# A change to a kernel

A Trainium2 kernel in raw Bass. Each change is traced through the code before it is run; then its result is given, and at the end why.

## The inputs

From the reference program:

~~~python
kernel_name = 'mk_adaln_attn_ffn_d1_seqx_r8_ba4d8b'
~~~

The reference program's inputs, by name, type and shape:

~~~text
x: float32 [8, 128, 512]
itok_B_0_23: int32 [8]
itok_B_4_50: int32 [8]
L0_cond_W: float32 [512, 512]
L0_cond_b: float32 [512]
L0_cond_lora_As: float32 [32, 512, 16]
L0_cond_lora_Bs: float32 [32, 16, 512]
L0_attn_scales_q: float32 [4, 4096]
L0_attn_scales_k: float32 [4, 1024]
L0_attn_scales_v: float32 [4, 1024]
L0_attn_scales_o: float32 [32, 512]
L0_attn_qw_q: int32 [512, 4096]
L0_attn_qw_k: int32 [512, 1024]
L0_attn_qw_v: int32 [512, 1024]
L0_attn_qw_o: int32 [4096, 512]
L0_cond2_A: float32 [64, 512, 16]
L0_cond2_B: float32 [64, 16, 512]
L0_ffn_gamma: float32 [512]
L0_ffn_beta: float32 [512]
L0_ffn_w1: float32 [512, 512]
L0_ffn_b1: float32 [512]
L0_ffn_w3: float32 [512, 512]
L0_ffn_b3: float32 [512]
~~~

## The kernel

This version passes the check below. Parts that the changes do not touch are left out, as marked.

~~~python
import concourse.bass as bass
from concourse import mybir
from contextlib import ExitStack
import numpy as np
F32 = mybir.dt.float32
F32R = mybir.dt.float32r
BF16 = mybir.dt.bfloat16
F16 = mybir.dt.float16
I32 = mybir.dt.int32
ALU = mybir.AluOpType
ACT = mybir.ActivationFunctionType
AX = mybir.AxisListType
P = 128
B = 8
D = 512
T = B * P
C = D // P
# ... lines 18 to 20 left out
HALF = T // 2
HB = B // 2
# ... lines 23 to 50 left out
def build(nc, x, ids_a, ids_b, W, bias, lora_a, lora_b, sc_q, sc_k, sc_v, sc_o, qw_q, qw_k, qw_v, qw_o,
# ... lines 52 to 54 left out
    with ctx:
        ctx.enter_context(nc.allow_non_contiguous_dma(reason="a bias of 512 values, one per partition"))
        def sb(name, shape, dt=F32):
            return ctx.enter_context(nc.sbuf_tensor(name, shape, dt))
        def sem(name):
            return ctx.enter_context(nc.semaphore(name))
# ... lines 61 to 71 left out
        accT = sb("accT", [P, C, T])
        h_hi = sb("h_hi", [P, C, T], F16)
# ... lines 74 to 86 left out
        v_now = sb("v_now", [P, B, P])
        raw_q = sb("raw_q", [P, 2, HALF])
        raw_k = sb("raw_k", [P, 2, HALF])
        raw_v = sb("raw_v", [P, 2, HALF])
        swap_q = sb("swap_q", [P, 2, HALF])
# ... lines 92 to 105 left out
        bias_gained = sb("bias_gained", [P, C])
# ... lines 107 to 112 left out
        unit, gain = sb("unit", [P, 1]), sb("gain", [P, 1])
# ... lines 114 to 121 left out
        WT = sb("WT", [P, C, D])
# ... lines 123 to 128 left out
        v_flat = v_now[:, :, :].rearrange("p b n -> p (b n)")
        eight = [stage[:, b, :] for b in range(4)] + [raw_v[:, 0, :], raw_v[:, 1, :], v_flat[:, 0:D], v_flat[:, D:2 * D]]
        x_nat = eight
        W_nat = [raw_q[:, 0, :], raw_q[:, 1, :], raw_k[:, 0, :], raw_k[:, 1, :]]
# ... lines 133 to 137 left out
        w_nat = [probs[:, i, j, :] for i in range(2) for j in range(2)] + [swap_q[:, 0, :], swap_q[:, 1, :], swap_k[:, 0, :], swap_k[:, 1, :]]
# ... lines 139 to 146 left out
        resid = [q_flat[:, b, :] for b in range(4)] + [WT[:, b, :] for b in range(4)]
        y_tmp, y_h, y_g = (raw_q, raw_k), rope_c, rope_s
        y_out = [t[:, f, :] for t in (probsT, swap_q, swap_k, probs[:, 1, :, :]) for f in range(2)]
# ... lines 150 to 158 left out
        pair = [ctx.enter_context(nc.psum_tensor(f"pair{n}", [P, 2, HALF], F32)) for n in range(3)]
        flow = [ctx.enter_context(nc.psum_tensor(f"flow{n}", [P, HALF], F32)) for n in range(2)]
        banks = [pair[n // 2][:, n % 2, :] for n in range(6)] + [flow[0][:, :], flow[1][:, :]]
# ... lines 162 to 170 left out
        consts_made, dve_own = sem("consts_made"), sem("dve_own")
        xT_done, xT_act, xT_dve = sem("xT_done"), sem("xT_act"), sem("xT_dve")
        WT_done, WT_dve, WT_act = sem("WT_done"), sem("WT_dve"), sem("WT_act")
        base_done = sem("base_done")
# ... lines 175 to 180 stand in the diff
        gain_made, scales_in_unit = sem("gain_made"), sem("scales_in_unit")
        ff_top, ff_rounded, ff_clipped = sem("ff_top"), sem("ff_rounded"), sem("ff_clipped")
        ffq_made, ffT_done, ffT_kept = sem("ffq_made"), sem("ffT_done"), sem("ffT_kept")
        diag_made, ffrow_done, ffrow_kept = sem("diag_made"), sem("ffrow_done"), sem("ffrow_kept")
        lowT_done, lowT_kept = sem("lowT_done"), sem("lowT_kept")
        early_proj, early_first, early_added = sem("early_proj"), sem("early_first"), sem("early_added")
        early_swap_q, early_swap_k = sem("early_swap_q"), sem("early_swap_k")
        early_cos, early_sin, early_scales = sem("early_cos"), sem("early_sin"), sem("early_scales")
        step_done, act_drained, dve_drained = sem("step_done"), sem("act_drained"), sem("dve_drained")
        swapped_q, swapped_k = sem("swapped_q"), sem("swapped_k")
# ... lines 191 to 194 left out
        vT_done, v_kept = sem("vT_done"), sem("v_kept")
# ... lines 196 to 219 left out
        Q, K, V, O, VALUES = "q", "k", "v", "o", "values"
        PERIOD = [[(Q, 0), (O, 1), (Q, 1), (Q, 2), (Q, 3), (K, 0), (O, 2), (O, 3), (K, 1), (O, 0)],
                  [(Q, 0), (O, 1), (Q, 1), (Q, 2), (Q, 3), (K, 2), (O, 2), (O, 3), (K, 3), (O, 0)],
                  [(Q, 0), (O, 1), (Q, 1), (Q, 2), (Q, 3), (V, 0), (O, 2), (V, 1), (O, 3), (V, 2), (O, 0)],
                  [(Q, 0), (O, 1), (Q, 1), (Q, 2), (V, 3), (Q, 3), (O, 2), (VALUES, 0), (O, 3), (O, 0)]]
        STEPS = [(h, s) for h in range(REP) for s in PERIOD[h]]
        SKIPPED = 3
        ADDED_BY_DMA = (O, 3)
        def present(h, s, first, last):
            if first and h == 0 and s[0] == O and s[1] > 0:
                return False
            return not (last and (s[0] in (K, V, VALUES) or s[0] == Q and h >= 2))
        def added_by_dma(h, s, last):
            return s == ADDED_BY_DMA and h % REP < REP - 1 and not (last and h >= 2)
        def by_act(h, s, last):
            return s[0] != O and s[1] == 0 or added_by_dma(h, s, last)
# ... lines 236 to 243 stand in the diff
            return at % 3 if at < len(STEPS) - 1 else 2
        ACT_GROUP = sum(by_act(h, s, False) for h, s in STEPS)
        DVE_GROUP = len(STEPS) - ACT_GROUP
        def steps_by(g, h, s, first, last):
            if h < 0:
                return len(STEPS) * g - SKIPPED - len(PERIOD[h]) + PERIOD[h].index(s) + 1
            done = [t for t in STEPS if present(*t, first, last)].index((h, s)) + 1
            return done if first else len(STEPS) * g + (done - SKIPPED)
        def drains_by(g, h, s, first, last):
# ... lines 253 to 255 left out
            if h < 0:
                later = [t for t in PERIOD[h][PERIOD[h].index(s) + 1:] if by_act(h, t, False) == act]
                return group * g - (skipped + len(later))
            mine = [t for t in STEPS if present(*t, first, last) and by_act(*t, last) == act]
            done = mine.index((h, s)) + 1
# ... lines 261 to 263 left out
        def before_on_pair(h, s, first, last):
            here = [t for t in STEPS if present(*t, first, last)]
            earlier = [t for t in here[:here.index((h, s))] if pair_of(*t, last, first) == pair_of(h, s, last, first)]
# ... lines 267 to 270 left out
            return [(t[0] - REP, t[1]) for t in STEPS if pair_of(*t) == pair_of(h, s, last)][-1]
        STEPS_LOOP = steps_by(NKV - 1, REP - 1, (O, 0), False, True)
        DRAINS_LOOP = drains_by(NKV - 1, REP - 1, (O, 0), False, True)
        Q_PAIRS = [pair[2], pair[1], pair[0], pair[2]]
        V_PAIRS = [pair[1], pair[0], pair[2], pair[1]]
# ... lines 276 to 295 left out
        def score_bank(f, last_head):
            return pair[2][:, f, :] if last_head else flow[f][:, :]
# ... lines 298 to 303 left out
            if not isinstance(n, int) or n > 0:
                eng.wait_ge(s, n)
        half = [slice(0, HALF), slice(HALF, T)]
# ... lines 307 to 312 stand in the diff
            return WT_dve, c + 1 - sum(k < c for k in W_BY_ACT)
        def early_bank(u, j):
            return banks[(j % 2, j, (j + 2) % 4)[(u == 2, u < 2, u == 3).index(True)]]
        def raw(kind):
            return {K: raw_k, V: raw_v}.get(kind, raw_q)
        def early_home(kind, f):
            return raw_v[:, 1, :] if kind == Q and f else raw(kind)[:, f, :]
        def flat(ap):
            return ap.rearrange("p f n -> p (f n)")
        def scale_slot(kind, n=0):
            return {K: 2, V: 3}.get(kind, n % 2)
        def seq(b):
            return slice(b * P, (b + 1) * P)
        def per_seq(ap):
            return ap.rearrange("p (b n) -> p b n", b=HB)
# ... lines 328 to 331 left out
        def _(sp):
            for m, chosen in enumerate((ids_a, ids_b)):
                sp.dma_start(ids[0:1, m, :], chosen.unsqueeze(0)).then_inc(d_ids, 16)
            for c in range(C):
                sp.dma_start(W_nat[c], W[seq(c), :]).then_inc(d_w[c], 16)
            sp.wait_ge(d_ids, 32)
            for b in range(B):
                ia = sp.value_load(ids[0:1, 0, b:b + 1], min_val=0, max_val=lora_a.shape[0] - 1)
                sp.dma_start(lA[:, :, lora_place(b)],
                             lora_a[bass.ds(ia, 1), :, :].rearrange("a (c p) r -> p (a c) r", p=P)).then_inc(d_la, 16)
                sp.dma_start(lB[lora_place(b), :],
                             lora_b[bass.ds(ia, 1), :, :].rearrange("a r o -> (a r) o")).then_inc(d_la, 16)
            def load_kv(g):
                wait(sp, wk_made, g)
                wait(sp, wv_made, g)
                for j, (w, landed) in enumerate(((qw_k, d_wk), (qw_v, d_wv))):
                    sp.dma_start(wkv_i[:, j, :, :], w[:, bass.ds(g * P, P)].rearrange("(c p) n -> p c n", p=P)).then_inc(landed, 16)
            def load_q(g):
                wait(sp, wq_made, REP * g)
                sp.dma_start(wq_i[:, :, :], qw_q[:, bass.ds(g * REP * P, REP * P)].rearrange("(c p) n -> p c n", p=P)).then_inc(d_wq, 16)
            def load_output(g, h):
                m = REP * g + h
                wait(sp, wo_made, m - 1)
                sp.dma_start(wo_i[:, h % 2, :], qw_o[bass.ds(m * P, P), :]).then_inc(d_wo[h % 2], 16)
            load_kv(0)
            load_q(0)
            for b in range(B):
                ib = sp.value_load(ids[0:1, 1, b:b + 1], min_val=0, max_val=low_a.shape[0] - 1)
                sp.dma_start(nA[:, :, b * R:(b + 1) * R],
                             low_a[bass.ds(ib, 1), :, :].rearrange("a (c p) r -> p (a c) r", p=P)).then_inc(d_na, 16)
                sp.dma_start(nB[b * R:(b + 1) * R, :],
# ... lines 363 to 365 left out
            def swap_half(kind, u, f, *before):
                into, done = (swap_k, early_swap_k) if kind == K else (swap_q, early_swap_q)
                for w in before:
                    sp.wait_ge(*w)
                sp.wait_ge(early_added, 3 * u + 3)
                for a, b in ((0, P // 2), (P // 2, 0)):
                    sp.dma_start(into[a:a + P // 2, f, :], early_home(kind, f)[b:b + P // 2, :]).then_inc(done, 16)
            def swap(into, source, done):
                for a, b in ((0, P // 2), (P // 2, 0)):
# ... lines 375 to 389 stand in the diff
                    if h == 1 and not last:
                        load_q(g + 1)
                        if loads:
                            load_kv(g + 2)
                    if present(h, (Q, 3), first, last):
                        sp.wait_ge(dve_drained, drains_by(g, h, (Q, 3), first, last))
                        wait(sp, q_sin, 2 * n + 2)
                        swap(swap_q, raw_q, swapped_q)
                    if h == 1 and not last:
                        sp.wait_ge(dve_drained, drains_by(g, h, (K, 3), first, last))
                        sp.wait_ge(k_roped, 2 * g + 2)
                        swap(swap_k, raw_k, swapped_k)
# ... lines 402 to 404 left out
            with sp.Fori(1, NKV - 2) as g:
# ... lines 406 to 408 left out
            for b in range(B):
                if b < LATE_OUT:
                    sp.wait_ge(out_made, b + 1)
                else:
                    sp.wait_ge(out_late, b - LATE_OUT + 1)
                sp.dma_start(out[LOW_ORDER[b], :, :], y_out[b]).then_inc(d_out[b % 2], 16)
            for s in d_out:
                sp.wait_ge(s, 16 * (B // 2))
        @block.gpsimd
        def _(pool):
# ... lines 419 to 426 left out
            pool.dma_start(bias_col[:, :], bias.rearrange("(c p) -> p c", p=P)).then_inc(d_bias, 16)
# ... lines 428 to 433 left out
            def early_part(table, source, into, f, done):
                pool.tensor_tensor(per_seq(into[:, f, :]), per_seq(source), on_each_seq(table), ALU.mult).then_inc(done, 1)
            def early_add(count, f, target, parts, done):
                pool.wait_ge(early_cos, count)
                pool.wait_ge(early_sin, count)
                pool.tensor_tensor(target[:, half[f]], parts[0][:, f, :], parts[1][:, f, :], ALU.add).then_inc(done, 1)
            pool.wait_ge(early_added, 3)
# ... lines 441 to 443 left out
            early_part(sin, swap_k[:, 0, :], swap_k, 0, early_sin)
            early_add(1, 0, kT, (k_turned, swap_k), k_roped)
            pool.wait_ge(early_added, 6)
            early_part(cos, early_home(Q, 0), rope_c, 0, early_cos)
            pool.wait_ge(early_swap_q, 32)
            early_part(sin, swap_q[:, 0, :], rope_s, 0, early_sin)
            pool.wait_ge(strips_done, 2 * C * HB)
            early_add(2, 0, qT[:, 0, :], (rope_c, rope_s), q_roped)
            pool.wait_ge(early_added, 9)
            early_part(cos, raw_k[:, 1, :], k_turned, 1, early_cos)
            pool.wait_ge(early_added, 12)
# ... lines 455 to 464 left out
            def body(g, first, last):
                for h in range(REP):
                    n = REP * g + h
                    ahead = not (last and h == 3)
                    def q_part(table, source, into, ready, done, f):
                        pool.wait_ge(*ready)
                        wait(pool, q_roped, 2 * n + f + 1)
                        pool.tensor_tensor(per_seq(into[:, f, :]), per_seq(source[:, f, :]), on_each_seq(table), ALU.mult).then_inc(done, 1)
                    def q_cosine(f):
                        ready = (early_added, 15) if first and h == 0 else (dve_drained, drains_by(g, h - 1, (Q, 3), first, last))
# ... lines 475 to 477 left out
                    def q_add(f):
                        pool.wait_ge(q_cos, 2 * n + f + 1)
                        pool.wait_ge(q_sin, 2 * n + f + 1)
                        pool.tensor_tensor(qT[:, (h + 1) % 2, half[f]], rope_c[:, f, :], rope_s[:, f, :], ALU.add).then_inc(q_roped, 1)
                    def k_cosine(f):
                        pool.wait_ge(swapped_k, 32 * g + 32)
                        pool.tensor_tensor(per_seq(raw_k[:, f, :]), per_seq(raw_k[:, f, :]), on_each_seq(cos), ALU.mult).then_inc(k_cos, 1)
                    def k_sine(f):
                        pool.wait_ge(swapped_k, 32 * g + 32)
                        pool.tensor_tensor(per_seq(swap_k[:, f, :]), per_seq(swap_k[:, f, :]), on_each_seq(sin), ALU.mult).then_inc(k_sin, 1)
                    def k_add(f):
# ... lines 489 to 491 left out
                        pool.tensor_tensor(kT[:, half[f]], raw_k[:, f, :], swap_k[:, f, :], ALU.add).then_inc(k_roped, 1)
                    def add_part(late):
# ... lines 494 to 496 left out
                        pool.dma_start(accT[:, c, :], part_out[:, :], accum_op=ALU.add).then_inc(d_added, 16)
# ... lines 498 to 566 left out
        def _(act):
# ... lines 568 to 571 left out
            def load_ff(k):
                act.dma_start(w_nat[k], (w1, w3)[k // C][seq(k % C), :]).then_inc(d_ff[k], 16)
            act.wait_ge(d_const, 16)
            act.activation(std[:, 0:1], ident[:, 0:1], ACT.Exp).then_inc(table_set, 1)
            def keep_x(b, bank):
                act.wait_ge(xT_done, b + 1)
                act.activation(accT[:, :, seq(b)], bank.rearrange("p (c n) -> p c n", c=C), ACT.Copy).then_inc(xT_act, 1)
            def keep_W(c):
                act.wait_ge(WT_done, c + 1)
                act.activation(WT[:, :, seq(c)], banks[4 + c].rearrange("p (c n) -> p c n", c=C), ACT.Copy).then_inc(WT_act, 1)
# ... lines 582 to 586 left out
            def keep_weights(k):
                m, oc = k // C, k % C
                act.wait_ge(ffT_done, k // 2 + 1)
                act.activation(ffT[:, m, :, oc * P:(oc + 2) * P].rearrange("p c (k n) -> p c k n", k=2),
                               banks[7 - k // 2 % 2].bitcast(BF16).rearrange("p (k c n) -> p c k n", k=2, c=C),
                               ACT.Copy).then_inc(ffT_kept, 1)
            def keep_upper(k):
                f, c = k // C, k % C
                act.wait_ge(strips_done, C * (HB * f + HB - 1) + c + 1)
                if f:
                    act.wait_ge(lo_made, c + 1)
                if k == 2 * C - 1:
# ... lines 599 to 604 stand in the diff
                m, c = k // C, k % C
                act.wait_ge(ff_top, k + 1)
                act.activation(w_nat[k], w_nat[k], ACT.Identity, bias=magic, scale=ff_inv[:, m, c:c + 1]).then_inc(ff_rounded, 1)
            def take_weights(k):
                act.wait_ge(ff_clipped, k + 1)
                act.activation(w_rounded[k], w_nat[k], ACT.Copy, bias=-HALF_MAGIC).then_inc(ffq_made, 1)
# ... lines 611 to 617 left out
            def dequant(dst, src, made):
                act.activation(dst, src, ACT.Copy, bias=-ZERO).then_inc(made, 1)
            def dequant_kv(g, j):
                landed, made = ((d_wk, wk_made), (d_wv, wv_made))[j]
                act.wait_ge(landed, 16 * g + 16)
                dequant(wkv[:, j, :, :], wkv_i[:, j, :, :], made)
# ... lines 624 to 626 left out
            def early(kind, u, f, n=0):
                act.wait_ge(early_proj, 4 * u + 1)
                act.activation(early_home(kind, f), early_bank(u, 0), ACT.Copy,
                               scale=sc_now[:, scale_slot(kind, n), 0:1]).then_inc(early_first, 1)
            def early_wide(kind, u, into, n=0):
                act.wait_ge(early_proj, 4 * u + 1)
                act.activation(flat(raw(kind)[:, :, :]), flat(into[:, :, :]), ACT.Copy,
                               scale=sc_now[:, scale_slot(kind, n), 0:1]).then_inc(early_first, 1)
            def exps(n, f, bank):
                act.wait_ge(negmax_done, 2 * n + f + 1)
                for b in range(HB):
                    e = act.activation(probs[:, 0, f, seq(b)], bank[:, seq(b)], ACT.Exp,
                                       bias=negmax[:, f, b:b + 1], accum_out=rowsum[:, f, b:b + 1])
# ... lines 640 to 649 left out
            dequant_kv(0, 0)
# ... lines 651 to 655 left out
            early(K, 0, 0)
            keep_weights(4)
            keep_weights(6)
            dequant_kv(0, 1)
            dequant_q(0, 1)
            early(Q, 1, 0)
            for k in range(C, 2 * C):
                keep_upper(k)
            early(K, 2, 1)
            for m in range(2):
                act.wait_ge(ffrow_done, m + 1)
                act.activation(ff_row[:, m, :], banks[2 + m], ACT.Copy).then_inc(ffrow_kept, 1)
            early(Q, 3, 1)
            act.wait_ge(early_cos, 2)
            act.wait_ge(early_swap_q, 32)
            early_wide(Q, 4, Q_PAIRS[0], n=1)
            exps(0, 0, score_bank(0, False))
            act.wait_ge(early_cos, 4)
            act.wait_ge(early_swap_q, 64)
            early_wide(V, 5, V_PAIRS[0])
            dequant_q(0, 2)
            act.wait_ge(lowT_done, 1)
# ... lines 678 to 687 stand in the diff
                    def drain_first(kind, n):
                        act.wait_ge(step_done, steps_by(g, h, (kind, 0), first, last))
                        act.activation(flat(raw(kind)[:, :, :]), flat(pair[pair_of(h, (kind, 0), last)][:, :, :]), ACT.Copy,
                                       scale=sc_now[:, scale_slot(kind, h), 0:1]).then_inc(act_drained, 1)
                    def keep_turned(f):
                        act.wait_ge(probsT_done, 2 * n + f + 1)
                        act.activation(probsT[:, f, :], flow[f][:, :], ACT.Copy).then_inc(probsT_kept, 1)
                    def normalise(f):
                        act.wait_ge(inv_done, 2 * n + f + 1)
                        for b in range(HB):
                            e = act.activation(probs[:, 0, f, seq(b)], probs[:, 0, f, seq(b)], ACT.Copy, scale=rowinv[:, f, b:b + 1])
                        e.then_inc(probs_done[f], 1)
                    def keep_values():
                        act.wait_ge(step_done, steps_by(g, h, (VALUES, 0), first, last))
                        act.activation(v_flat, flat(pair[pair_of(h, (VALUES, 0))][:, :, :]), ACT.Copy).then_inc(act_drained, 1)
                    def seed_mask(f):
# ... lines 704 to 706 left out
                        act.activation(per_seq(flow[f][:, :]), on_each_seq(tri), ACT.Copy).then_inc(mask_seeded, 1)
                    def keep_upper_context(f):
                        act.wait_ge(pv_done, 2 * n + f + 1)
                        act.activation(ctx_hi[:, h % 2, half[f]], flow[f][:, :], ACT.Copy,
                                       scale=ctx_gain[:, 0:1]).then_inc(ctx_kept, 1)
                    def part_output():
                        _, c = ADDED_BY_DMA
                        if not present(h, (O, c), first, last) or not added_by_dma(h, (O, c), last):
# ... lines 715 to 718 left out
                        act.activation(part_out[:, :], flat(pair[pair_of(h, (O, c), last, first)][:, :, :]), ACT.Copy,
                                       scale=so_now[:, (h - 1) % 2, c:c + 1]).then_inc(act_drained, 1)
                    def drain_query():
                        act.wait_ge(q_scale_set, n + 1)
                        act.wait_ge(q_cos, 2 * n + 2)
                        act.wait_ge(swapped_q, 32 * n + 32)
                        drain_first(Q, n + 2)
# ... lines 726 to 731 left out
                        exps(n, 0, score_bank(0, last and h == 3))
                    if h < 2 and not last and not (first and h == 0):
                        dequant_kv(g + 1, h)
# ... lines 735 to 742 stand in the diff
                    if not (last and h >= 2):
                        normalise(1)
                        keep_upper_context(0)
# ... lines 746 to 749 left out
                    if h == 0 and not last:
                        act.wait_ge(k_scale_set, g + 1)
                        act.wait_ge(k_roped, 2 * g + 2)
                        drain_first(K, g + 1)
# ... lines 754 to 759 left out
                    if h == 3 and not last:
                        keep_values()
                    part_output()
                    seed_mask(1)
                    if h < REP - 1 and present(h + 1, (Q, 0), False, last) or h == REP - 1 and not last:
# ... lines 765 to 767 left out
            act.activation(low_sum[:, 1:2], low_sum[:, 0:1], ACT.Copy, scale=-1.0 / D).then_inc(low_mean, 1)
            act.wait_ge(low_mean, 1)
            act.activation(low_aT[:, :], low_aT[:, :], ACT.Identity, bias=low_sum[:, 1:2]).then_inc(low_centred, 1)
            act.activation(std[:, 0:1], ident[:, 0:1], ACT.Sqrt).then_inc(table_set, 1)
            act.wait_ge(d_rows, 64)
            for c in range(C):
                act.wait_ge(lowh_done, HB * (c + 1))
                act.activation(accT[:, c, :], accT[:, c, :], ACT.Identity, bias=b3_col[:, c:c + 1]).then_inc(b3_added, 1)
# ... lines 776 to 781 left out
            def keep_residual(b):
                act.wait_ge(resT_done, b + 1)
                act.activation(resid[b], RESID[b], ACT.Copy).then_inc(res_kept, 1)
            def keep_yT(m, b):
                act.wait_ge(yT_done[m], b + 1)
                act.activation(y_qT[:, m, b % 2, :, :], turned_rows(m, b).rearrange("p (c n) -> p c n", c=C),
                               ACT.Copy, bias=-HALF_ZERO).then_inc(yT_kept[m], 1)
            def round_rows(m, b):
                act.wait_ge(top_found[m], b + 1)
                src = y_g[:, b % 2, :] if m else y_ln[b]
                act.activation(y_tmp[m][:, b % 2, :], src, ACT.Identity, bias=magic,
                               scale=y_inv[:, m, b:b + 1]).then_inc(rounded[m], 1)
# ... lines 794 to 847 left out
        def _(dve):
# ... lines 849 to 856 left out
            def find_scales(p):
                m, c = 2 * p // C, 2 * p % C
                src = (probs[:, 0, :, :], probs[:, 1, :, :], swap_q[:, :, :], swap_k[:, :, :])[p]
                scale, inv = ff_scale[:, m, c:c + 2], ff_inv[:, m, c:c + 2]
# ... lines 861 to 864 left out
                dve.reciprocal(inv, scale).then_inc(ff_top, 2)
                for i in (c, c + 1):
                    dve.tensor_scalar(diag[:, m, seq(i)], ident, ff_scale[:, m, i:i + 1], None, ALU.mult).then_inc(diag_made, 1)
# ... lines 868 to 870 left out
            def keep_x(b, bank):
                dve.wait_ge(xT_done, b + 1)
                dve.tensor_copy(accT[:, :, seq(b)], bank.rearrange("p (c n) -> p c n", c=C)).then_inc(xT_dve, 1)
# ... lines 874 to 879 left out
            def peak_of_x(i):
                peak(x_peaks[:, i:i + 1], (flat(stage[:, 0:2, :]), flat(stage[:, 2:4, :]), flat(raw_v[:, :, :]), v_flat)[i],
# ... lines 882 to 896 left out
            def make_gain():
# ... lines 898 to 907 left out
                link(dve.reciprocal(gain[:, :], unit[:, :]))
                dve.tensor_scalar(bias_gained[:, :], bias_col[:, :], gain[:, 0:1], None, ALU.mult).then_inc(gain_made, 1)
# ... lines 910 to 912 left out
            def keep_W(c):
                dve.wait_ge(WT_done, c + 1)
                dve.tensor_copy(WT[:, :, seq(c)], banks[4 + c].rearrange("p (c n) -> p c n", c=C)).then_inc(WT_dve, 1)
# ... lines 916 to 934 left out
            def make_context_gain():
# ... lines 936 to 938 left out
                link(dve.tensor_scalar(ctx_unit[:, :], ctx_bound[:, :], UNIT_OF_BOUND, None, ALU.mult))
                link(dve.reciprocal(ctx_gain[:, :], ctx_unit[:, :]))
                by_column = so_cols[:, :, :].rearrange("p h c -> p (h c)")
# ... lines 942 to 952 stand in the diff
                for k in range(C * f, C * f + C):
                    if k < C * f + C - 1:
                        make_upper(k + 1)
# ... lines 956 to 983 left out
            def early_groups(kind, u, f, n=0):
                into = early_home(kind, f)
                dve.wait_ge(early_first, u + 1)
                for j in range(1, C):
                    dve.wait_ge(early_proj, 4 * u + j + 1)
                    if j > 1:
                        dve.wait_ge(early_added, 3 * u + j - 1)
                    dve.scalar_tensor_tensor(out=into, in0=early_bank(u, j), scalar=sc_now[:, scale_slot(kind, n), j:j + 1], in1=into,
                                             op0=ALU.mult, op1=ALU.add).then_inc(early_added, 1)
            def early_wide(kind, u, pairs, n=0, then=None):
                into = flat(raw(kind)[:, :, :])
                dve.wait_ge(early_first, u + 1)
                for j in range(1, C):
                    dve.wait_ge(early_proj, 4 * u + j + 1)
                    if j > 1:
                        dve.wait_ge(early_added, 3 * u + j - 1)
                    dve.scalar_tensor_tensor(out=into, in0=flat(pairs[j][:, :, :]), scalar=sc_now[:, scale_slot(kind, n), j:j + 1],
                                             in1=into, op0=ALU.mult, op1=ALU.add).then_inc(early_added, 1)
                    if then:
                        then(j)
            def maxima(n, f, last_head=False):
                dve.wait_ge(scores_done, 2 * n + f + 1)
                dve.tensor_reduce(negmax[:, f, :], per_seq(score_bank(f, last_head)), AX.X, ALU.max, negate=True).then_inc(negmax_done, 1)
            dve.wait_ge(early_scales, 3)
            early_groups(K, 0, 0)
            early_groups(Q, 1, 0)
            make_context_gain()
            split_half(1)
            early_groups(K, 2, 1)
            early_groups(Q, 3, 1)
            early_wide(Q, 4, Q_PAIRS, n=1, then=lambda j: maxima(0, 0) if j == 1 else None)
            early_wide(V, 5, V_PAIRS)
            maxima(0, 1)
# ... lines 1017 to 1022 stand in the diff
                    def drain(kind, j):
                        if not present(h, (kind, j), first, last):
                            return
                        dve.wait_ge(step_done, steps_by(g, h, (kind, j), first, last))
                        if j == 1:
                            dve.wait_ge(act_drained, drains_by(g, 0 if kind == K else h, (kind, 0), first, last))
                        else:
                            at = {(K, 2): 0, (K, 3): 1, (V, 2): 2, (V, 3): 2}.get((kind, j), h)
                            dve.wait_ge(dve_drained, drains_by(g, at, (kind, j - 1), first, last))
                        into = flat(raw(kind)[:, :, :])
                        dve.scalar_tensor_tensor(out=into, in0=flat(pair[pair_of(h, (kind, j), last, first)][:, :, :]),
                                                 scalar=sc_now[:, scale_slot(kind, h), j:j + 1], in1=into,
                                                 op0=ALU.mult, op1=ALU.add).then_inc(dve_drained, 1)
                    def add_output(c):
                        if not present(h, (O, c), first, last) or added_by_dma(h, (O, c), last):
# ... lines 1038 to 1045 left out
                        a = accT[:, c, :]
                        dve.scalar_tensor_tensor(out=a, in0=flat(pair[pair_of(h, (O, c), last, first)][:, :, :]),
                                                 scalar=so_now[:, (h if c == 0 else h - 1) % 2, c:c + 1],
                                                 in1=a, op0=ALU.mult, op1=ALU.add).then_inc(dve_drained, 1)
                    def split_context(f):
                        dve.wait_ge(ctx_kept, 2 * n + f + 1)
                        dve.scalar_tensor_tensor(out=ctx_lo[:, h % 2, half[f]], in0=flow[f][:, :], scalar=ctx_gain[:, 0:1],
# ... lines 1053 to 1058 stand in the diff
                        add_output(2)
# ... lines 1060 to 1066 stand in the diff
                        drain(K, 2)
                    if h == 3:
                        drain(Q, 3)
                    if not (last and h >= 2):
# ... lines 1071 to 1082 left out
                    if h == 0:
                        drain(K, 1)
                    if h == 1:
                        drain(K, 3)
# ... lines 1087 to 1089 left out
                    if not (last and h == 3):
                        inverse(n + 1, 0)
# ... lines 1092 to 1094 left out
            for i, c in enumerate(range(1, C)):
                dve.wait_ge(step_done, STEPS_LOOP + i + 1)
                dve.wait_ge(dve_drained, drains_by(NKV - 1, REP - 1, (O, c), False, True))
                a = accT[:, c, :]
                dve.scalar_tensor_tensor(out=a, in0=flat(pair[TAIL_PAIR[c]][:, :, :]), scalar=so_now[:, (NH - 1) % 2, c:c + 1],
# ... lines 1100 to 1196 left out
        def _(pe):
# ... lines 1198 to 1221 left out
            def turn_scales():
# ... lines 1223 to 1229 left out
                for c in range(C):
                    a = P + 2 * C * NKV + NH * c
                    mm = pe.transpose(banks[6][:, a:a + NH], so_nat[:, seq(c)], ident[0:NH, 0:NH])
                mm.then_inc(scT_done, 1)
            def turn_weights(k):
# ... lines 1235 to 1238 left out
                for i in range(2):
                    for c in range(C):
                        mm = pe.transpose(bank[:, (i * C + c) * P:(i * C + c + 1) * P], w_rounded[k + i][:, seq(c)], ident_b[:, :])
                mm.then_inc(ffT_done, 1)
            def linear_chunk(k, c):
                f, o = k // C, k % C
                return pe.matmul(linear_bank(k), WT[:, c, seq(o)], accT[:, c, half[f]], start=(c == 0), stop=(c == C - 1),
                                 skip_group_check=True)
            def linear(k):
                for c in range(C):
                    linear_chunk(k, c)
            def lora_round(f, s):
                wait(pe, strips_done, C * (HB * f + s))
                for o in range(C):
                    q = (o + s) % HB
                    mm = pe.matmul(linear_bank(C * f + o)[:, seq(q)], lB[STRIPS[q], seq(o)], uT[STRIPS[q], seq(f)],
                                   start=False, stop=True, skip_group_check=True)
                    mm.then_inc(strips_done, 1)
            def linear_part(k, b):
                pe.wait_ge(*kept_W(k))
                pe.wait_ge(xT_act, max(b, k) + 1)
                for c in range(C):
                    pe.matmul(linear_bank(k)[:, seq(b)], WT[:, c, seq(k)], accT[:, c, seq(b)],
                              start=(b == 0 and c == 0), stop=(c == C - 1), skip_group_check=True)
# ... lines 1263 to 1280 left out
            linear(2)
            linear(3)
# ... lines 1283 to 1288 left out
            pe.wait_ge(peaks_made, 1)
            pe.transpose(banks[5][0:N_PEAKS, 0:P], peaks[:, :], ident).then_inc(peaks_turned, 1)
            pe.wait_ge(scT_kept, 4)
# ... lines 1292 to 1300 stand in the diff
                                    3: ((ffrow_kept, 1), (ffrow_kept, 2), (early_added, 8), (early_added, 9))}.get(
                                        u, ((early_first, u),) + ((early_added, 3 * (u - 1) + 1), (early_added, 3 * (u - 1) + 2), (early_added, 3 * (u - 1) + 3)))[j]
                    wait(pe, freed, count)
                    if u == 2:
                        pe.wait_ge(lo_made, C + j + 1)
                    w = {K: wkv[:, 0, j, :], V: wkv[:, 1, j, :]}.get(kind)
                    if w is None:
                        w = wq[:, n, j, :]
                    pe.matmul(early_bank(u, j), w, h_hi[:, j, half[f]], start=True, stop=False)
                    pe.matmul(early_bank(u, j), w, h_lo[:, j, half[f]], start=False, stop=True).then_inc(early_proj, 1)
            def scores(f, par, bank, masked=False):
                if not masked:
                    pe.matmul(bank, ident_b[:, :], on_each_seq(tri_b[:, :]), start=True, stop=False)
                for b in range(HB):
                    t = seq(HB * f + b)
                    mm = pe.matmul(bank[:, seq(b)], qT[:, par, t], kT[:, t], start=False, stop=(b == HB - 1), skip_group_check=masked)
                mm.then_inc(scores_done, 1)
            def turn_values(f, bank):
                for b in range(HB):
                    mm = pe.transpose(bank[:, seq(b)], raw_v[:, f, seq(b)], ident)
                mm.then_inc(vT_done, 1)
            def double_step(into, w, upper, lower):
                for f in range(2):
                    pe.matmul(into[:, f, :], w, upper[:, half[f]], start=True, stop=False)
                    mm = pe.matmul(into[:, f, :], w, lower[:, half[f]], start=False, stop=True)
                mm.then_inc(step_done, 1)
            def early_wide(kind, j, into):
                w = wkv[:, 1, j, :] if kind == V else wq[:, 1, j, :]
                for f in range(2):
# ... lines 1330 to 1336 stand in the diff
            pe.wait_ge(wk_made, 1)
            early_project(K, 0, 0)
            turn_weights(4)
            turn_weights(6)
            pe.wait_ge(wq_made, 1)
            early_project(Q, 1, 0)
            pe.wait_ge(ffT_kept, 4)
            linear_chunk(6, 0)
            linear_chunk(7, 0)
            for s in range(HB):
                lora_round(1, s)
                if s < HB - 1:
                    linear_chunk(6, s + 1)
            for c in range(1, C):
                mm = linear_chunk(7, c)
            mm.then_inc(base_done, 1)
            pe.wait_ge(diag_made, 2 * C)
            for m in range(2):
                pe.wait_ge(early_added, 5 + m)
                pe.matmul(banks[2 + m], ones, diag[:, m, :], start=True, stop=True).then_inc(ffrow_done, 1)
            early_project(K, 2, 1)
            early_project(Q, 3, 1)
            pe.wait_ge(wq_made, 2)
            early_wide(Q, 0, Q_PAIRS[0])
            pe.wait_ge(early_first, 4)
            pe.wait_ge(early_added, 10)
            early_wide(Q, 1, Q_PAIRS[1])
# ... lines 1364 to 1366 left out
            pe.wait_ge(early_added, 12)
            early_wide(Q, 2, Q_PAIRS[2])
            pe.wait_ge(early_first, 5)
            early_wide(Q, 3, Q_PAIRS[3])
            pe.wait_ge(wv_made, 1)
            for j in range(3):
                pe.wait_ge(early_added, 13 + j)
                early_wide(V, j, V_PAIRS[j])
                if j == 0:
                    pe.wait_ge(d_na, 16 * 2 * B)
                    for c in range(C):
                        mm = pe.transpose(banks[7][:, seq(c)], nB[:, seq(c)], ident)
# ... lines 1379 to 1382 left out
            for c in range(C):
                mm = pe.transpose(banks[6][:, seq(c)], nA[:, c, :], ident)
            mm.then_inc(lowT_done, 1)
            pe.wait_ge(lowT_kept, 1)
# ... lines 1387 to 1396 stand in the diff
                    def free_pair(kind, j):
                        before = before_on_pair(h, (kind, j), first, last)
                        if before is not None:
                            drained = act_drained if by_act(*before, last and before[0] >= 0) else dve_drained
                            pe.wait_ge(drained, drains_by(g, *before, first, last))
                        elif pair_of(h, (kind, j), last, first) == 2:
                            pe.wait_ge(v_kept, 2)
                        else:
                            pe.wait_ge(early_added, 16 if pair_of(h, (kind, j), last, first) == 0 else 18)
                    def project(kind, j):
                        if not present(h, (kind, j), first, last):
                            return
                        if j == 0:
                            ready, count = {Q: (wq_made, n + 3), K: (wk_made, g + 2), V: (wv_made, g + 2)}[kind]
                            pe.wait_ge(ready, count)
                        w = {Q: wq[:, h % 2, j, :], K: wkv[:, 0, j, :], V: wkv[:, 1, j, :]}[kind]
                        free_pair(kind, j)
                        double_step(pair[pair_of(h, (kind, j), last, first)], w, h_hi[:, j, :], h_lo[:, j, :])
                    def output(c):
                        if not present(h, (O, c), first, last):
# ... lines 1417 to 1422 left out
                        double_step(pair[pair_of(h, (O, c), last, first)], wo[:, slot, seq(c)], ctx_hi[:, slot, :], ctx_lo[:, slot, :])
                    def turn_probs(f):
                        pe.wait_ge(probs_done[f], n + 1)
                        if last and h == 3:
                            pe.wait_ge(ctx_split, 2 * (n - 1) + f + 1)
                        for b in range(HB):
                            mm = pe.transpose(flow[f][:, seq(b)], probs[:, 0, f, seq(b)], ident)
                        mm.then_inc(probsT_done, 1)
                    def context(f):
                        if first and h == 0:
                            pe.wait_ge(v_kept, f + 1)
# ... lines 1434 to 1436 left out
                        for b in range(HB):
                            mm = pe.matmul(flow[f][:, seq(b)], v_now[:, HB * f + b, :], probsT[:, f, seq(b)],
                                           start=(b == 0), stop=(b == HB - 1), skip_group_check=True)
                        mm.then_inc(pv_done, 1)
                    def values_ahead():
                        pe.wait_ge(dve_drained, drains_by(g, h, (V, 3), first, last))
                        free_pair(VALUES, 0)
                        into = pair[pair_of(h, (VALUES, 0))]
                        for f in range(2):
                            for b in range(HB):
                                mm = pe.transpose(into[:, f, seq(b)], raw_v[:, f, seq(b)], ident)
                        mm.then_inc(step_done, 1)
                    def scores_ahead(f):
# ... lines 1450 to 1454 left out
                            pe.wait_ge(act_drained, drains_by(g, 1, (O, 3), first, last))
                        else:
                            pe.wait_ge(mask_seeded, 2 * REP * g + 2 * h + f + 1)
# ... lines 1458 to 1463 stand in the diff
                        output(3)
                        turn_probs(0)
                        turn_probs(1)
                        context(0)
                        context(1)
                        scores_ahead(0)
                        scores_ahead(1)
# ... lines 1471 to 1481 stand in the diff
                    turn_probs(1)
# ... lines 1483 to 1494 stand in the diff
            over_groups(pe, body)
            for c in range(1, C):
                here = [t for t in STEPS if present(*t, False, True) and pair_of(*t, True) == TAIL_PAIR[c]]
                pe.wait_ge(dve_drained, drains_by(NKV - 1, *[t for t in here if not by_act(*t, True)][-1], False, True))
                slot = (NH - 1) % 2
                double_step(pair[TAIL_PAIR[c]], wo[:, slot, seq(c)], ctx_hi[:, slot, :], ctx_lo[:, slot, :])
            for c in range(C):
                pe.wait_ge(dve_drained, DRAINS_LOOP + c)
                for q in range(HB):
                    mm = pe.matmul(flow[0][STRIPS[q], 0:2 * P], low_bT[:, c, STRIPS[q]], accT[:, c, two_seqs(q)],
                                   start=(c == 0), stop=(c == C - 1), skip_group_check=True)
# ... lines 1506 to 1508 left out
            for b in LOW_ORDER:
                pe.matmul(banks[b], low_h[STRIPS[b // 2], seq(b % 2)], low_aT[STRIPS[b // 2], :],
                          start=True, stop=True).then_inc(low_done, 1)
            def scaled_product(b):
                seat = LOW_ORDER[b]
                pe.matmul(SCALED[b], low_h[STRIPS[seat // 2], seq(seat % 2)], low_gT[STRIPS[seat // 2], :], start=True, stop=True).then_inc(scaled_done, 1)
# ... lines 1515 to 1518 left out
            def turn_residual(b):
# ... lines 1520 to 1527 left out
                for c in range(C):
                    mm = pe.transpose(RESID[b][:, seq(c)], accT[:, c, seq(LOW_ORDER[b])], ident)
                mm.then_inc(resT_done, 1)
            def turn_rows(m, b):
# ... lines 1532 to 1540 left out
                for c in range(C):
                    mm = pe.transpose(turned_rows(m, b)[:, seq(c)], rounded_rows(m, b)[:, seq(c)], ident_h[:, :])
# ... lines 1543 to 1622 left out
~~~

## The check

Each version is built for the chip and then run in the instruction-level simulator with its race detector on. The run must end, and the outputs must be finite and agree with the reference within bounds. A version can fail by a data race, a semaphore race, a deadlock, NaN or inf, wrong values, a read of memory that it has not written, or a refusal by the build. The simulator fills memory that was never written with NaN and refuses most reads of bytes that still belong to an earlier tile.

## Change 1, to the kernel above

~~~diff
--- before.py
+++ after.py
@@ -175,6 +175,7 @@
         scT_done, scT_kept = sem("scT_done"), sem("scT_kept")
         u_done, u_kept, strips_done = sem("u_done"), sem("u_kept"), sem("strips_done")
         h_gained, hi_made, lo_made = sem("h_gained"), sem("hi_made"), sem("lo_made")
+        hi_by_act = sem("hi_by_act")
         peaks_made, peaks_turned = sem("peaks_made"), sem("peaks_turned")
         tops_made, tops_spread = sem("tops_made"), sem("tops_spread")
         outputs_in_unit = sem("outputs_in_unit")
@@ -236,8 +237,8 @@
         def dma_adds(g, h):
             return (REP - 1) * g + h
         def pair_of(h, s, last=False, first=False):
-            if first and h == 0 and s in ((Q, 2), (Q, 3)):
-                return 3 - s[1]
+            if first and h == 0:
+                return [t for t in PERIOD[0] if present(0, t, True, False)].index(s) % 3
             if last and h >= 2:
                 return 1 - s[1] % 2 if s[1] else 1
             at = STEPS.index((h, s))
@@ -307,6 +308,7 @@
         def linear_bank(k):
             return banks[k]
         W_BY_ACT = (1, 2)
+        HI_BY_ACT = C + 1
         def kept_W(c):
             if c in W_BY_ACT:
                 return WT_act, W_BY_ACT.index(c) + 1
@@ -375,15 +377,15 @@
                     sp.dma_start(into[a:a + P // 2, :, :], source[b:b + P // 2, :, :]).then_inc(done, 16)
             swap_half(K, 0, 0)
             swap_half(Q, 1, 0)
+            load_kv(1)
             swap_half(K, 2, 1, (early_swap_k, 32))
             swap_half(Q, 3, 1, (early_swap_q, 32))
-            load_kv(1)
+            sp.wait_ge(early_sin, 4)
+            sp.wait_ge(early_added, 15)
+            swap(swap_q, raw_q, swapped_q)
             for m, row in enumerate((gamma, beta, b1)):
                 sp.dma_start(rows[:, m, :], row.partition_broadcast(P)).then_inc(d_rows, 16)
             sp.dma_start(b3_col[:, :], b3.rearrange("(c p) -> p c", p=P)).then_inc(d_rows, 16)
-            sp.wait_ge(early_sin, 4)
-            sp.wait_ge(early_added, 15)
-            swap(swap_q, raw_q, swapped_q)
             def body(g, first, last, loads=True):
                 for h in range(REP):
                     n = REP * g + h
@@ -599,6 +601,9 @@
                     act.wait_ge(base_done, 1)
                 act.activation(h_scaled[:, c, :], linear_bank(k), ACT.Identity, bias=bias_gained[:, c:c + 1],
                                scale=gain[:, 0:1]).then_inc(h_gained, 1)
+                if k == HI_BY_ACT:
+                    act.activation(h_hi[:, c, half[f]], linear_bank(k), ACT.Identity, bias=bias_gained[:, c:c + 1],
+                                   scale=gain[:, 0:1]).then_inc(hi_by_act, 1)
             for k in range(C, 2 * C):
                 load_ff(k)
             def round_weights(k):
@@ -678,10 +683,8 @@
             act.activation(low_bT[:, :, :], banks[7].rearrange("p (c n) -> p c n", c=C), ACT.Copy).then_inc(lowT_kept, 1)
             act.wait_ge(lowT_done, 2)
             act.activation(low_aT[:, :], banks[6], ACT.Copy).then_inc(lowT_kept, 1)
+            dequant_kv(1, 0)
             act.wait_ge(outputs_in_unit, 1)
-            for f in range(2):
-                act.wait_ge(vT_done, f + 1)
-                act.activation(v_now[:, HB * f:HB * f + HB, :], per_seq(banks[4 + f]), ACT.Copy).then_inc(v_kept, 1)
             def body(g, first, last):
                 for h in range(REP):
                     n = REP * g + h
@@ -735,8 +738,6 @@
                     if present(h, (Q, 0), first, last):
                         drain_query()
                     exps(n, 1, score_bank(1, last and h == 3))
-                    if first and h == 0:
-                        dequant_kv(g + 1, h)
                     if last and h >= 2:
                         normalise(1)
                     keep_turned(0)
@@ -942,11 +943,16 @@
                 dve.tensor_scalar(by_column, by_column, ctx_unit[:, 0:1], None, ALU.mult).then_inc(outputs_in_unit, 1)
             def make_upper(k):
                 f, c = k // C, k % C
+                if k == HI_BY_ACT:
+                    return
                 dve.wait_ge(h_gained, k + 1)
                 dve.tensor_copy(h_hi[:, c, half[f]], h_scaled[:, c, :]).then_inc(hi_made, 1)
             def make_lower(k):
                 f, c = k // C, k % C
-                dve.wait_ge(hi_made, k + 1)
+                if k == HI_BY_ACT:
+                    dve.wait_ge(hi_by_act, 1)
+                else:
+                    dve.wait_ge(hi_made, k + 1 - (k > HI_BY_ACT))
                 dve.tensor_tensor(h_lo[:, c, half[f]], h_scaled[:, c, :], h_hi[:, c, half[f]], ALU.subtract).then_inc(lo_made, 1)
             def split_half(f):
                 make_upper(C * f)
@@ -1017,6 +1023,9 @@
             def body(g, first, last):
                 for h in range(REP):
                     n = REP * g + h
+                    def keep_values(f):
+                        dve.wait_ge(vT_done, f + 1)
+                        dve.tensor_copy(v_now[:, HB * f:HB * f + HB, :], per_seq(banks[4 + f])).then_inc(v_kept, 1)
                     def inverse(n, f):
                         dve.wait_ge(exp_done, 2 * n + f + 1)
                         dve.reciprocal(rowinv[:, f, :], rowsum[:, f, :]).then_inc(inv_done, 1)
@@ -1053,6 +1062,9 @@
                                                  in1=ctx_hi[:, h % 2, half[f]], op0=ALU.mult, op1=ALU.subtract).then_inc(ctx_split, 1)
                     if first and h == 0:
                         inverse(n, 0)
+                        for f in range(2):
+                            keep_values(f)
+                        inverse(n, 1)
                     add_output(1)
                     if last and h >= 2:
                         inverse(n, 1)
@@ -1060,7 +1072,7 @@
                         add_output(3)
                     for j in range(1, C):
                         drain(*((V, 3) if h == 3 and j == 3 else (Q, j)))
-                        if j == 1 and not (last and h >= 2):
+                        if j == 1 and not (last and h >= 2) and not (first and h == 0):
                             inverse(n, 1)
                     split_context(0)
                     if h == 1:
@@ -1292,9 +1304,13 @@
             turn_weights(2)
             pe.wait_ge(tops_made, 1)
             pe.matmul(banks[5][:, P:P + N_PEAKS], ones[0:N_PEAKS, :], peak_diag[:, :], start=True, stop=True).then_inc(tops_spread, 1)
+            def linear_piece(k, b):
+                pe.matmul(linear_bank(k)[:, seq(b)], WT[:, 0, seq(k - C)], accT[:, 0, seq(HB + b)], start=(b == 0), stop=False,
+                          skip_group_check=True)
             pe.wait_ge(u_kept, 1)
             for s in range(HB):
                 lora_round(0, s)
+                linear_piece(4, s)
             def early_project(kind, u, f, n=0):
                 for j in range(C):
                     freed, count = {2: ((early_first, 2), (early_added, 4), (early_first, 3), (early_added, 7)),
@@ -1330,7 +1346,8 @@
                     pe.matmul(into[:, f, :], w, h_hi[:, j, half[f]], start=True, stop=False)
                     mm = pe.matmul(into[:, f, :], w, h_lo[:, j, half[f]], start=False, stop=True)
                 mm.then_inc(early_proj, 1)
-            linear(4)
+            for c in range(1, C):
+                linear_chunk(4, c)
             pe.wait_ge(gain_made, 1)
             linear(5)
             pe.wait_ge(lo_made, C)
@@ -1387,10 +1404,6 @@
             pe.wait_ge(k_roped, 2)
             pe.wait_ge(q_roped, 2)
             scores(1, 0, score_bank(1, False))
-            pe.wait_ge(early_added, 18)
-            for f in range(2):
-                turn_values(f, banks[4 + f])
-            pe.wait_ge(lowT_kept, 2)
             def body(g, first, last):
                 for h in range(REP):
                     n = REP * g + h
@@ -1458,6 +1471,11 @@
                         pe.wait_ge(q_roped, 2 * n + 2 + f + 1)
                         scores(f, (h + 1) % 2, score_bank(f, last and h == 2), seeded(h, last))
                     project(Q, 0)
+                    if first and h == 0:
+                        pe.wait_ge(early_added, 18)
+                        for f in range(2):
+                            turn_values(f, banks[4 + f])
+                        pe.wait_ge(lowT_kept, 2)
                     output(1)
                     if last and h >= 2:
                         output(2)
@@ -1471,11 +1489,8 @@
                         output(0)
                         continue
                     project(Q, 1)
-                    if not (first and h == 0):
-                        turn_probs(0)
+                    turn_probs(0)
                     project(Q, 2)
-                    if first and h == 0:
-                        turn_probs(0)
                     project(*((V, 3) if h == 3 else (Q, 3)))
                     context(0)
                     project(*((K, 0), (K, 2), (V, 0), (Q, 3))[h])
@@ -1483,12 +1498,14 @@
                     output(2)
                     if h == 2:
                         project(V, 1)
+                    if first and h == 0:
+                        project(K, 1)
                     context(1)
                     if h == 3:
                         values_ahead()
                     output(3)
                     scores_ahead(0)
-                    if h < 3:
+                    if h < 3 and not (first and h == 0):
                         project(*((K, 1), (K, 3), (V, 2))[h])
                     output(0)
                     scores_ahead(1)
~~~

### Trace

1. The diff, in order.
 - New semaphore `hi_by_act`.
 - `pair_of` for `first and h == 0` becomes the index among the present steps mod 3 (pairs 0 to 2, six banks).
 - New constant `HI_BY_ACT = C + 1` = 5.
 - SP: `load_kv(1)` and the first `swap(swap_q, ...)` move earlier (wkv_i, swap_q, rows).
 - ACT: `keep_upper(5)` also writes h_hi.
 - ACT: `dequant_kv(1, 0)` moves ahead of the body, and the v_now copies leave ACT.
 - DVE: `make_upper(5)` is skipped and the `hi_made` counts are adjusted.
 - DVE: new `keep_values(f)` in the first head, with `inverse(n, 1)` moved forward.
 - PE: `linear_piece(4, s)` on banks[4] between LoRA rounds, and `linear(4)` loses c=0.
 - PE: `turn_values` moves behind `project(Q, 0)`, `turn_probs(0)` ahead of (Q,2), and (K,1) ahead of `context(1)` in the first head.

2. `pair_of`, first group, h=0. `present` drops O with index above 0, leaving Q0, Q1, Q2, Q3, K0, K1, O0. The new pairs are Q0:0, Q1:1, Q2:2, Q3:0, K0:1, K1:2, O0:0. The old values were Q0:0, Q1:2, Q2:1, Q3:0, and K0 by `at % 3` with at=5, so 2; K1 at=8, so 2; O0 at=9, so 0. K0 therefore moves from pair 2 to pair 1. Question: does every user of the pair pass `first`?

3. Users.
 - PE: `double_step(pair[pair_of(h, (kind, j), last, first)], ...)` passes it, as do `free_pair` and `before_on_pair`.
 - DVE: `drain` and `add_output` pass it.
 - ACT: `part_output` passes it.
 - ACT: `drain_first` reads `flat(pair[pair_of(h, (kind, 0), last)][:, :, :])`, with no `first`, and the diff leaves that line alone. For (Q,0) this gives 0 either way. For (K,0) it gives 5 % 3 = 2, while PE now writes pair 1.

4. Is that call reached in the first group? `if h == 0 and not last:` leads to `drain_first(K, g + 1)`, so yes, with g=0. ACT waits `step_done` for (K,0), then reads pair[2]. That pair holds (Q,2) until PE's next user of it, (K,1), writes it.

5. Question: does anything keep PE's (K,1) write to pair[2] behind ACT's read? `project(K, 1)` has no weight wait, since j is not 0. `free_pair` takes the last earlier step on pair 2, which is (Q,2); it is not by ACT, so the wait is on `dve_drained`. It never names ACT's drain of (K,0). Between (K,0) and (K,1), PE runs `turn_probs(1)`, which waits `probs_done[1]`. ACT raises that in `normalise(1)`, which precedes `drain_first(K)` on ACT's queue, so it does not cover the read. `output(2)` returns at once in this head. Then comes `project(K, 1)`, before `context(1)`.

6. The opposite order: does ACT's read wait for (K,1)? It waits `step_done` only up to (K,0), plus `k_scale_set` and `k_roped`. None of these follows (K,1). A TensorE write and a ScalarE read of banks 4 and 5 are left unordered. The Trainium skill's PSUM page says two engines on one bank and quadrant at once is a collision, and that guarding goes by bank. ACT would also scale (Q,2)'s or (K,1)'s product as (K,0)'s, so the values would be wrong under any timing.

7. In the old code K0 and K1 both sat on pair 2. `before_on_pair` for (K,1) then returned (K,0), drained by ACT, and the wait on `act_drained` covered the read. The change removes exactly that edge.

8. HI_BY_ACT. `keep_upper(5)` writes h_hi[:, 1, half 1] as F16 from PSUM banks[5]; an F16 output to SBUF is legal for ScalarE. `make_lower(5)` waits `hi_by_act` 1. h_scaled is covered because `make_upper(6)`, issued before `make_lower(5)`, waits `h_gained` 7. Counts: k=4 waits 5; k=6 is the sixth increment and waits 7-1=6; k=7 waits 7. Banks[5] is next written by Q_PAIRS[0], after `lo_made` C+j+1 up to 8, so after ACT's second read. Closed.

9. `linear_piece(4, s)`. b=0 starts and clears banks[4]'s bits. b=1 to 3 use `start=False` on disjoint columns whose bits are clear, so they overwrite. Then `linear_chunk(4, c)` for c=1 to 3 accumulates, with no second start. The LoRA rounds for f=0 touch banks 0 to 3. The waits for accT's second half lie in omitted lines and are not judged.

10. V copies. `turn_values` waits `early_added` 18, the last V addition, and writes banks 4 and 5. DVE's copies wait `vT_done` 1 and 2 and raise `v_kept`. (Q,2) on pair 2 has no earlier step there, so `free_pair` waits `v_kept` 2. Q0 on pair 0 waits 16 (V's j=1, on pair 0). Q1 on pair 1 waits 18 (V's j=3, on pair 1). `context(f)` waits `v_kept` f+1. Closed.

11. Deadlock question: DVE now waits `exp_done` 2 before draining (Q,1). ACT's `exps(n, 1)` needs `drain_query`, hence Q0 from PE and `negmax_done` 2 from `maxima(0, 1)`, issued before the body. None needs the later DVE drains. PE at `turn_probs(0)` waits on `inverse(n, 0)`, which comes first on DVE. No cycle in the printed lines.

12. `load_kv(1)` waits `wk_made` 1 and `wv_made` 1, which ACT raises before `early(Q, 1, 0)`; neither needs the later swaps. `dequant_kv(1, 0)` overwrites wkv K after `early(Q, 3, 1)` waited `early_proj` 13, past the last K projection at 12. Closed.

13. Weighing. The sole fault is the stale pair in `drain_first(K)`. It yields an unordered PE write against an ACT read of pair[2] on every schedule, in the first head. The wrong K values would only show at the output comparison, so the race detector should speak first. The forecast is a data race on pair[2].

Verdict before the run: it fails with a data race (chance of passing: 3 in 100).

### Result

The version failed with a data race.

~~~text
PsumBankConflict: PSUM bank conflict (core 0): Activation READ(pair2) and the earlier PE WRITE(pair2) both use PSUM bank 4, partitions 0-31, and nothing orders them: the earlier instruction is PE instruction #328 and engine Activation is only synchronized with PE instructions through #326.
Prior Instruction I-3400 :  PE Matmult out=[dt.float32@pair2_set:[[1024, 128], [1, 512]]] in=[dt.float16@h_lo_set+1024:[[4096, 128], [1, 512]], dt.float16@wkv_set+128:[[1024, 128], [1, 128]]] start_tensor_calc=False stop_tensor_calc=True tile_size=(128, 128) tile_position=(0, 0) 
Current Instruction I-1275 : ACT Activation wait:S[step_done]>=5 out=[dt.float32@raw_k_set:[[1024, 128], [1, 1024]]] in=[dt.float32@pair2_set:[[1024, 128], [1, 1024]], 0, dt.float32@sc_now_set+8:[[16, 128], [1, 1]], 0] func=ActivationFunctionType.Copy  update:S[act_drained]++1
~~~

## Trying a fix

Steps 3 to 7 found it: `drain_first(K, 1)` omits `first`. The message's Activation waiting `step_done` >= 5 reads pair2 for (K,0), which PE wrote to pair 1, while PE's #328 is (K,1) writing pair2, beyond #326. `drain_first` must pass `first`.

~~~diff
--- before.py
+++ after.py
@@ -691,5 +691,5 @@
                     def drain_first(kind, n):
                         act.wait_ge(step_done, steps_by(g, h, (kind, 0), first, last))
-                        act.activation(flat(raw(kind)[:, :, :]), flat(pair[pair_of(h, (kind, 0), last)][:, :, :]), ACT.Copy,
+                        act.activation(flat(raw(kind)[:, :, :]), flat(pair[pair_of(h, (kind, 0), last, first)][:, :, :]), ACT.Copy,
                                        scale=sc_now[:, scale_slot(kind, h), 0:1]).then_inc(act_drained, 1)
                     def keep_turned(f):
~~~

ACT now reads (K,0) from pair 1, behind `step_done` 5. The next writer of pair 1 is (Q,0) of head 1, whose `free_pair` waits `act_drained` for (K,0). (K,1) on pair 2 needs only the drain of (Q,2), as it already waits. No count changes. A second fault could still sit in the later handover from the first head or in omitted lines, but the printed orders of drains and steps agree. Chance of passing: 90 in 100.

The patched version passed the check.

The run confirms that passing `first` in `drain_first` suffices for this check, outputs included; the patched version was not run on a chip. The patch cures the fault: ACT reads the pair that PE wrote, no wait is added, and nothing of the change is given up. The printed lines show no other place to mend: `keep_values` on ACT and `values_ahead` on PE also omit `first`, but run only at head 3, where `pair_of` ignores it.

## Why change 1 failed

Rule: the PSUM page of the Trainium skill has two engines kept apart by bank and quadrant, and the check enforces it. Before the change both K steps sat on pair 2, so `free_pair` for (K, 1) waited `act_drained` for (K, 0), which covered the read.

A chip would be harmed: the collision is possible, and even without one ACT would take the wrong product as K's first part (not run).

The trace in hindsight. Steps 3 to 7 decided it, and they hold: the call without `first`, its reach in the first group, and the missing edge to (K, 1).

Step 9 left the wait for accT's second half open, on omitted lines; the patched version, with the same piece, settles it for the simulator, as it does the deadlock question of step 11.

To carry over. When a mapping from step to PSUM pair gains a case under a defaulted argument, check that every caller, on each engine, passes that argument wherever the new case gives another pair.
